# A change to a kernel

A Trainium2 kernel in raw Bass. Each change is traced through the code before it is run; then its result is given, and at the end why.

## The inputs

From the reference program:

~~~python
kernel_name = 'mk_adaln_d2_jaxref_r8_3db664'
~~~

The reference program's inputs, by name, type and shape:

~~~text
L0_attn_x: float32 [32, 256, 128]
L0_attn_Wq: float32 [128, 128]
L0_attn_Wk: float32 [32, 128]
L0_attn_Wv: float32 [32, 128]
L0_attn_Wo: float32 [128, 128]
L0_attn_E: float32 [255, 8]
L0_ffn_Wg: float32 [16, 128]
L0_ffn_W1: float32 [16, 128, 128]
L0_ffn_b1: float32 [16, 128]
L0_ffn_W2: float32 [16, 128, 128]
L0_ffn_b2: float32 [16, 128]
L0_ffn_W3: float32 [16, 128, 128]
L0_ffn_b3: float32 [16, 128]
L0_c: float32 [32, 128]
L0_wmod: float32 [128, 768]
L1_attn_W_in: float32 [512, 128]
L1_attn_conv_w: float32 [256, 1, 4]
L1_attn_conv_b: float32 [256]
L1_attn_W_x: float32 [40, 256]
L1_attn_W_dt: float32 [256, 8]
L1_attn_b_dt: float32 [256]
L1_attn_A_log: float32 [256, 16]
L1_attn_D_param: float32 [256]
L1_attn_W_out: float32 [128, 256]
L1_ffn_weight: float32 [128, 128]
L1_ffn_aux_weight1: float32 [128, 128]
L1_ffn_aux_weight2: float32 [128, 128]
L1_ffn_bias: float32 [128]
L1_c: float32 [32, 128]
L1_wmod: float32 [128, 768]
~~~

## The kernel

This version passes the check below. Parts that the changes do not touch are left out, as marked.

~~~python
from contextlib import ExitStack
import concourse.bass as bass
from concourse import mybir
F32 = mybir.dt.float32
BF16 = mybir.dt.bfloat16
I32 = mybir.dt.int32
ALU = mybir.AluOpType
ACT = mybir.ActivationFunctionType
AX_X = mybir.AxisListType.X
P = 128
B, T, D = 32, 256, 128
PAIRS = B // 2
TOK = 2 * T
TILES = TOK // P
# ... lines 15 to 25 left out
ALL_CHUNKS = CHUNKS * PAIRS
ALL_GROUPS = GROUPS * PAIRS
# ... lines 28 to 31 left out
NE, NG, TOPK, TOPG, ROUTE_SCALE = 16, 4, 4, 2, 2.5
WROWS = 32
WB = 3
BPARTS = 3
DI, NH, NS, DTR, KC = 256, 2, 16, 8, 4
DC = 16
SG = 2
BATCHES = 32
HB = 6
RING = 4
# ... lines 42 to 48 stand in the diff
    ("wo_x", (P, G * D)), ("e_shift", (QB * HD, NB * T)), ("wg_t", (P, NE)), ("w1_t", (P, NE * P)),
    ("w3_t", (P, NE * P)), ("w2_t", (P, NE * P)), ("b1_r", (1, NE * P)), ("b3_c", (P, NE)), ("b2_r", (WROWS, D)),
    ("one_of", (BPARTS, BPARTS)), ("c_t", (P, 2 * B)), ("wmod", (P, 2 * 6 * D)), ("win_t", (P, 2 * DI)),
    ("conv_w", (P, NH * KC)), ("conv_b", (P, NH)), ("wx_bc", (P, NH * 2 * NS)), ("wx_dt", (DTR, DI)),
    ("wdt_t", (DTR, DI)), ("b_dt", (P, NH)), ("a_log", (P, FETCHES * SG)), ("d_par", (P, NH)),
    ("wout_t", (P, NH * D)), ("ffn_w_t", (P, D)), ("ffn_a1", (P, D)), ("ffn_a2", (P, D)), ("ffn_b", (P, 1)),
    ("ident", (P, P)), ("mask_d", (P, G * QB)), ("sel_r", (P, P)), ("tie", (P, NG * NG)), ("sel_d", (P, 2 * 32)),
]
def build(nc, dram, out, q_rows, w_rows_d, dt_rows, bc_rows):
    ctx = ExitStack()
    with ctx:
# ... lines 60 to 63 left out
        bank = [ctx.enter_context(nc.psum_tensor(f"bank{k}", [P, 512], F32)) for k in range(8)]
# ... lines 65 to 84 left out
        ident = sb("ident", [P, P])
# ... lines 86 to 96 left out
        w_sb = ke[96:128, 1536:2048]
# ... lines 98 to 105 left out
        x_a = sb("x_a", [P, TILES, D])
# ... lines 107 to 125 left out
        w_bc = sb("w_bc", [P, WB, TOK])
        y_b = sb("y_b", [P, TOK])
        xn_s = y_b[:, :].rearrange("p (t d) -> p t d", t=TILES)
        x_b = sb("x_b", [P, 2, TILES, D])
# ... lines 130 to 159 left out
        we = sb("we", [P, TILES, WROWS])
        def ln_buffers(name, xn, s_done):
            return dict(st=sb("st_" + name, [P, TILES, 6]), mv=sb("mv_" + name, [P, TILES, 2]), sd=sb("sd_" + name, [P, TILES]),
                        rstd=sb("rstd_" + name, [P, TILES]), nw=sb("nw_" + name, [P, TILES]), xn=xn,
                        s_st=sem(name + "_st"), s_mv=sem(name + "_mv"), s_nw=sem(name + "_nw"), s_rstd=sem(name + "_rstd"),
                        s_xn=sem(name + "_xn"), s_tr=sem(name + "_tr"), s_h=s_done)
        a_h, b_h, n_h, f_h = sem("a_h"), sem("b_h"), sem("n_h"), sem("f_h")
        LN_A = ln_buffers("a", xn_a, a_h)
        LN_B = ln_buffers("b", xn_b, b_h)
        LN_S = ln_buffers("n", xn_s, n_h)
        LN_F = ln_buffers("f", xn_f, f_h)
# ... lines 171 to 177 left out
        ffn_w_t, ffn_a1, ffn_a2, ffn_m1 = (x_b[:, 0, k, :] for k in range(4))
# ... lines 179 to 184 left out
        loads = [("wq_t", flat(wq_t)), ("wk_t", flat(wk_t)), ("wv_t", flat(wv_t)), ("c_t", c_t), ("wmod", wmod),
                 ("conv_w", flat(conv_w)), ("conv_b", flat(conv_b)), ("wx_dt", wx_dt), ("wdt_t", wdt_t), ("b_dt", flat(b_dt)),
                 ("a_log", flat(neg_a)), ("d_par", flat(d_par)), ("ffn_w_t", ffn_w_t), ("ffn_a1", ffn_a1),
                 ("ffn_a2", ffn_a2), ("ffn_b", flat(ffn_b)), ("ident", flat(ident))]
# ... lines 189 to 195 left out
        with nc.Block() as block:
# ... lines 197 to 201 left out
            def _(pool):
                nc.gpsimd.memset(we[:, :, :], 0.0)
# ... lines 204 to 220 left out
            def _(act):
# ... lines 222 to 225 left out
                for k in range(NH):
                    nc.scalar.activation(w_dtx[:, k, :], bank[1 + k][:, 0:DI], ACT.Copy)
                act.wait_ge(s_m1, 1)
                nc.scalar.activation(ffn_m1, bank[3][:, 0:D], ACT.Copy).then_inc(s_m1c, 1)
                act.wait_ge(s_wc, 1)
                nc.scalar.activation(ffn_w[:, :], bank[4][:, 0:D], ACT.Copy)
            @block.vector
            def _(dve):
                nc.vector.memset(ones, 1.0)
                dve.wait_ge(loaded, LOADED)
                nc.vector.tensor_scalar(conv_b[:, :], conv_b[:, :], 0.5, None, ALU.mult)
                dve.wait_ge(s_nega, 1)
                nc.vector.tensor_scalar(neg_a[:, :], neg_a[:, :], -1.0, None, ALU.mult)
                dve.wait_ge(s_mod, 1)
                n = 0
                for m in range(12):
# ... lines 242 to 246 left out
                    else:
                        nc.vector.tensor_scalar(sgn, src, 0.0, 2.0, ALU.is_ge, ALU.mult).then_inc(s_modv, 1)
                        nc.vector.tensor_scalar(mod[:, m, :], src, -1.0, None, ALU.mult).then_inc(s_modv, 1)
# ... lines 250 to 255 left out
                        nc.vector.scalar_tensor_tensor(mod[:, m, :], sgn, -1.0, mod[:, m, :], ALU.add, ALU.mult).then_inc(s_modv, 1)
# ... lines 257 to 260 left out
        q_out = sem("q_out")
# ... lines 262 to 264 left out
        a_s, a_max, a_exp, a_t, a_tc, a_pv, a_ao, a_inv, a_dg, a_r, a_on = (
            sem("a_" + n) for n in ("s", "max", "exp", "t", "tc", "pv", "ao", "inv", "dg", "r", "on"))
        a_wo, a_y, a_back, a_res = (sem("a_" + n) for n in ("wo", "y", "back", "res"))
        m_logit, m_exp, m_ch, m_wt, m_cp, m_out = (sem("m_" + n) for n in ("logit", "exp", "ch", "wt", "cp", "out"))
        m_in = [sem(f"m_in{k}") for k in range(WB)]
        m_g, m_t, m_a, m_u, m_b, m_p, m_w2 = (sem("m_" + n) for n in ("g", "t", "a", "u", "b", "p", "w2"))
        b_y, b_back, b_x = sem("b_y"), sem("b_back"), sem("b_x")
# ... lines 272 to 279 left out
        f_o, f_y, f_bk, f_x3, f_m, f_t, f_g, f_x = (sem("f_" + n) for n in ("o", "y", "bk", "x3", "m", "t", "g", "x"))
        o_out = [sem(f"o_out{k}") for k in range(2)]
        loaded_e, b2_done = sem("loaded_e"), sem("b2_done")
        def scale_of(m, p, b):
            return mod[:, m, 2 * p + b:2 * p + b + 1]
        def half(ap, b):
            return ap[:, b * T:(b + 1) * T]
        def tile(ap, t):
            return ap[:, t * P:(t + 1) * P]
# ... lines 289 to 297 stand in the diff
        def chunk_due(lag, st):
            n, rest = divmod(st - lag, 4)
            return n if rest == 0 and 0 <= n < ALL_CHUNKS else None
        def group_due(lag, st):
            n, rest = divmod(st - lag, GROUP_STEPS)
# ... lines 303 to 309 stand in the diff
            return (p, BATCH_AT.index(rest)) if rest in BATCH_AT and 0 <= p < PAIRS else None
        def groups_valued(st):
            return max(0, min(ALL_GROUPS, (st - 1 - VALUES) // GROUP_STEPS + 1))
        def ln_stats_vector(dve, L, x, p):
            if p:
                dve.wait_ge(L["s_xn"], p)
            for t in range(TILES):
                last = nc.vector.bn_stats(L["st"][:, t, :], x[:, t, :])
            last.then_inc(L["s_st"], 1)
            dve.wait_ge(L["s_st"], p + 1)
# ... lines 320 to 327 stand in the diff
            nc.gpsimd.tensor_scalar(v, L["mv"][:, :, 1], EPS, None, ALU.add).then_inc(L["s_nw"], 1)
            pool.wait_ge(L["s_nw"], n + 1)
            nc.gpsimd.tensor_scalar(y.bitcast(I32), v.bitcast(I32), -0.5, float(ROOT_SEED), ALU.mult, ALU.add).then_inc(L["s_nw"], 1)
            n += 2
            for k in range(ROOT_STEPS):
                pool.wait_ge(L["s_nw"], n)
                nc.gpsimd.tensor_tensor(t, v, y, ALU.mult).then_inc(L["s_nw"], 1)
                pool.wait_ge(L["s_nw"], n + 1)
                nc.gpsimd.tensor_tensor(t, t, y, ALU.mult).then_inc(L["s_nw"], 1)
# ... lines 337 to 361 stand in the diff
            for t in range(TILES):
                last = nc.tensor.transpose(tile(dst, t), L["xn"][:, t, :], ident[:, :])
            last.then_inc(L["s_tr"], 1)
        def ln_out_scalar(act, L, p, shift, scale, src, h):
            act.wait_ge(L["s_tr"], p + 1)
            for b in range(2):
                last = nc.scalar.activation(half(h, b), half(src, b), ACT.Identity, bias=scale_of(shift, p, b),
# ... lines 369 to 373 left out
            last.then_inc(done, 1)
        def back_tensor(y, dst, done):
            for t in range(TILES):
                last = nc.tensor.transpose(tile(dst, t), tile(y, t), ident[:, :])
            last.then_inc(done, 1)
        def a_turned_tensor(pe, p, st):
            if groups_valued(st):
# ... lines 381 to 389 stand in the diff
            ln_out_scalar(act, LN_A, p, SA, CA, bank[3], h_a)
        def a_keys_tensor(pe, p):
            pe.wait_ge(a_h, p + 1)
            nc.tensor.matmul(bank[3][96:128, :], wk_t[:, :], h_a[:, :], start=True, stop=True).then_inc(a_k, 1)
        def a_keys_scalar(act, p):
            act.wait_ge(a_k, p + 1)
            if p >= 2:
                for q in range(PIECES):
                    act.wait_ge(ke_in[q], 32 * (p - 1))
            nc.scalar.activation(k_t[p % 2], bank[3][96:128, :], ACT.Copy).then_inc(a_kc, 1)
# ... lines 400 to 404 left out
        def a_values_in_scalar(act, p):
# ... lines 406 to 408 left out
            nc.scalar.activation(v_s[:, p % 2, :, :], bank[3][:, 0:TILES * KROWS].rearrange("p (t c) -> p t c", t=TILES),
                                 ACT.Copy).then_inc(a_vc, 1)
# ... lines 411 to 415 left out
        def a_query_scalar(act, p):
            act.wait_ge(a_q, p + 1)
            nc.scalar.activation(q_tok[:, :, :], tokens(bank[3]), ACT.Copy, scale=(1.0 / HD) ** 0.5).then_inc(a_qc, 1)
        def a_store_sync(sp, p):
# ... lines 420 to 424 left out
            sp.dma_start(q_rows.rearrange("(t q) c -> q t c", q=P), q_tok[:, :, :]).then_inc(q_out, 16)
        def a_scatter_sync(sp, p, b, k):
            sp.wait_ge(q_out, 16 * (p + 1))
# ... lines 428 to 477 left out
        def a_turn_tensor(pe, n):
# ... lines 479 to 481 left out
            for kh in range(2):
                for k in range(2):
                    last = nc.tensor.transpose(tile(bank[2], 2 * kh + k), probs[:, n % 2, k, kh * P:(kh + 1) * P], ident[:, :])
            last.then_inc(a_t, 1)
        def a_turn_scalar(act, n):
# ... lines 487 to 490 left out
            nc.scalar.activation(probs_t[:, :, i0:i0 + 2, :].rearrange("p k i c -> p k (i c)"),
                                 bank[2][:, :].rearrange("p (k c) -> p k c", k=2), ACT.Copy).then_inc(a_tc, 1)
        def a_values_tensor(pe, n):
            p, g = divmod(n, GROUPS)
            pe.wait_ge(a_tc, CPG * (n + 1))
            if n:
                pe.wait_ge(a_on, n)
            if g == 0:
# ... lines 499 to 511 stand in the diff
                    last = nc.tensor.matmul(
                        bank[3][32 * r:32 * r + 32, :].rearrange("p (i g a) -> p i g a", g=G, a=QB),
                        v_s[:, p % 2, 2 * (g // 2) + kh, :], pt[:, kh, :, :, :, r], start=(kh == 0), stop=(kh == 1))
            last.then_inc(a_pv, 1)
        def a_values_scalar(act, n):
            act.wait_ge(a_pv, n + 1)
            if n:
                act.wait_ge(a_on, n)
            nc.scalar.activation(ao_raw[:, :], bank[3][:, :], ACT.Copy).then_inc(a_ao, 1)
        def a_inverse_vector(dve, n):
# ... lines 522 to 527 left out
            nc.vector.tensor_tensor(dg[:, :, :], rinv[:, cols].unsqueeze(2).broadcast_to([P, BPG, G * QB]),
                                    mask_d[:, :].unsqueeze(1).broadcast_to([P, BPG, G * QB]), ALU.mult).then_inc(a_dg, 1)
# ... lines 530 to 534 left out
        def a_scale_vector(dve, n):
            dve.wait_ge(a_r, n + 1)
            if n >= 2 and n % 2 == 0:
                dve.wait_ge(a_wo, n // 2)
            cols = slice(BPG * (n % 2), BPG * (n % 2 + 1))
            nc.vector.tensor_tensor(ao[:, cols, :, :].rearrange("p i g a -> p (i g a)"), ao_raw[:, :], bank[3][:, :],
# ... lines 541 to 546 stand in the diff
            last.then_inc(a_wo, 1)
        def a_out_scalar(act, p, b):
            act.wait_ge(a_wo, 2 * p + b + 1)
            nc.scalar.activation(half(y_a, b), half(bank[3], b), ACT.Identity, bias=0.0, scale=scale_of(GA, p, b)).then_inc(a_y, 1)
        def a_back_tensor(pe, p):
            pe.wait_ge(a_y, 2 * p + 2)
            back_tensor(y_a, bank[3], a_back)
        def a_end_vector(dve, p):
            dve.wait_ge(a_back, p + 1)
            dve.wait_ge(xr_in, 16 * (p + 1))
            if p >= 2:
                dve.wait_ge(b_x, p - 1)
            nc.vector.tensor_tensor(x1[:, p % 2, :, :], x_res[:, :, :], tokens(bank[3]), ALU.add).then_inc(a_res, 1)
        def b_stats_vector(dve, p):
            dve.wait_ge(a_res, p + 1)
            ln_stats_vector(dve, LN_B, x1[:, p % 2, :, :], p)
        def b_turned_tensor(pe, p):
            pe.wait_ge(a_res, p + 1)
            ln_tensor(pe, LN_B, bank[3], p)
        def b_norm_scalar(act, p):
            act.wait_ge(a_back, p + 1)
            ln_norm_scalar(act, LN_B, x1[:, p % 2, :, :], p)
        def b_turned_scalar(act, p):
            if p >= 2:
                act.wait_ge(m_u, NE * (p - 1))
            ln_out_scalar(act, LN_B, p, SB, CB, bank[3], h_b[:, p % 2, :])
# ... lines 573 to 577 left out
        def m_logits_scalar(act, p):
            act.wait_ge(m_logit, p + 1)
            if p:
                act.wait_ge(m_ch, ROUTE_STEPS * p)
            nc.scalar.activation(gate[:, :, :].rearrange("p t e -> p (t e)"), bank[3][:, 0:TILES * NE], ACT.Exp,
                                 scale=-1.0).then_inc(m_exp, 1)
        def m_route_vector(dve, p, k):
# ... lines 585 to 588 left out
            if ROUTE_STEPS * p + k:
                dve.wait_ge(m_ch, ROUTE_STEPS * p + k)
# ... lines 591 to 606 left out
            elif k == 4:
                nc.vector.tensor_tensor(ties[:, :, :, :].rearrange(flat_g), ties[:, :, :, :].rearrange(flat_g),
                                        tie[:, :].unsqueeze(1).broadcast_to([P, TILES, NG * NG]), ALU.mult).then_inc(m_ch, 1)
# ... lines 610 to 615 left out
            elif k == 8:
                nc.vector.tensor_tensor(masked[:, :, :].rearrange(flat_e, g=NG), score[:, :, :].rearrange(flat_e, g=NG), open_,
                                        ALU.mult).then_inc(m_ch, 1)
# ... lines 619 to 634 left out
            elif k == 14:
                nc.vector.scalar_tensor_tensor(equal[:, :, :], prefix[:, :, :], TOPK + 0.5, equal[:, :, :], ALU.is_lt,
                                               ALU.mult).then_inc(m_ch, 1)
            elif k == 15:
                nc.vector.tensor_tensor(picked[:, :, :], picked[:, :, :], equal[:, :, :], ALU.add).then_inc(m_ch, 1)
            elif k == 16:
                nc.vector.tensor_tensor(picked[:, :, :], picked[:, :, :], score[:, :, :], ALU.mult).then_inc(m_ch, 1)
            elif k == 17:
                nc.vector.tensor_reduce(few[:, :], picked[:, :, :], AX_X, ALU.add).then_inc(m_ch, 1)
            elif k == 18:
                nc.vector.reciprocal(few[:, :], few[:, :]).then_inc(m_ch, 1)
            elif k == 19:
# ... lines 647 to 665 stand in the diff
                for k in range(WB):
                    sp.wait_ge(m_in[k], 16 * len(range(k, NE * p, WB)))
            sp.dma_start(w_rows_d, w_sb[0:NE, :]).then_inc(m_out, 16)
        def m_fetch_sync(sp, p, e):
            n = NE * p + e
            if e == 0:
                sp.wait_ge(m_out, 16 * (p + 1))
            if n >= WB:
                sp.wait_ge(m_p, n - WB + 1)
# ... lines 675 to 689 stand in the diff
            nc.tensor.matmul(bank[4][:, :], w1_t[:, e, :], h_b[:, p % 2, :], start=False, stop=True).then_inc(m_g, 1)
        def m_tanh_scalar(act, p, e):
            n = NE * p + e
            act.wait_ge(m_g, n + 1)
            if n >= 2:
                act.wait_ge(m_a, n - 1)
            nc.scalar.activation(th[:, n % 2, :], bank[4][:, :], ACT.Tanh, scale=0.5).then_inc(m_t, 1)
        def m_silu_vector(dve, p, e):
            n = NE * p + e
            dve.wait_ge(m_t, n + 1)
            if n >= 3:
                dve.wait_ge(m_w2, n - 2)
            nc.vector.scalar_tensor_tensor(zh[:, n % 3, :], th[:, n % 2, :], 1.0, bank[4][:, :], ALU.add, ALU.mult).then_inc(m_a, 1)
# ... lines 703 to 705 left out
        def m_up_vector(dve, p, e):
# ... lines 707 to 709 left out
            nc.vector.scalar_tensor_tensor(zh[:, n % 3, :], bank[4][:, :], b3_c[:, e:e + 1], zh[:, n % 3, :],
                                           ALU.add, ALU.mult).then_inc(m_b, 1)
        def m_weigh_gpsimd(pool, p, e):
            n = NE * p + e
            pool.wait_ge(m_b, n + 1)
            pool.wait_ge(m_in[n % WB], 16 * (n // WB + 1))
            nc.gpsimd.tensor_tensor(zh[:, n % 3, :], zh[:, n % 3, :], w_bc[:, n % WB, :], ALU.mult).then_inc(m_p, 1)
        def m_down_tensor(pe, p, e):
            n = NE * p + e
            pe.wait_ge(m_p, n + 1)
            nc.tensor.matmul(bank[5][:, :], w2_t[:, e, :], zh[:, n % 3, :], start=False, stop=(e == NE - 1)).then_inc(m_w2, 1)
        def m_end_scalar(act, p):
            act.wait_ge(m_w2, NE * (p + 1))
# ... lines 723 to 729 stand in the diff
            if p >= 2:
                dve.wait_ge(o_out[p % 2], 16 * (p // 2))
            nc.vector.tensor_tensor(x_b[:, p % 2, :, :], x1[:, p % 2, :, :], tokens(bank[4]), ALU.add).then_inc(b_x, 1)
        def s_stats_vector(dve, p):
            dve.wait_ge(b_x, p + 1)
            ln_stats_vector(dve, LN_S, x_b[:, p % 2, :, :], p)
        def s_norm_scalar(act, p):
            act.wait_ge(b_back, p + 1)
# ... lines 738 to 743 stand in the diff
                act.wait_ge(s_dbx, BATCHES * p)
                act.wait_ge(s_da, BATCHES * p)
            ln_out_scalar(act, LN_S, p, 6 + SA, 6 + CA, bank[4], h_s)
        def s_in_x_tensor(pe, p, h):
            pe.wait_ge(n_h, p + 1)
            if h:
# ... lines 750 to 759 left out
        def s_conv_vector(dve, p, h, back):
            a, x = (ap.rearrange("p (b t) -> p b t", b=2) for ap in (acc[:, h, :], bank[6][:, :]))
            if back == 0:
# ... lines 763 to 765 left out
                nc.vector.tensor_scalar(a, x, conv_w[:, h, KC - 1:KC], None, ALU.mult).then_inc(s_cv, 1)
            elif back < KC:
                dve.wait_ge(s_cv, KC * (2 * p + h) + back)
                nc.vector.scalar_tensor_tensor(a[:, :, back:], x[:, :, 0:T - back], conv_w[:, h, KC - 1 - back:KC - back],
                                               a[:, :, back:], ALU.mult, ALU.add).then_inc(s_cv, 1)
            else:
                dve.wait_ge(s_cv, KC * (2 * p + h + 1))
                nc.vector.tensor_scalar(act_z[:, h, :], acc[:, h, :], 0.5, conv_b[:, h:h + 1], ALU.mult, ALU.add).then_inc(s_cz, 1)
# ... lines 774 to 776 left out
        def s_silu_vector(dve, p, h):
# ... lines 778 to 781 left out
            nc.vector.scalar_tensor_tensor(x_conv[:, h, :], act_t[:, h, :], 1.0, act_z[:, h, :], ALU.add, ALU.mult).then_inc(s_xc, 1)
# ... lines 783 to 787 left out
        def s_zgate_vector(dve, p, h):
# ... lines 789 to 791 left out
            nc.vector.scalar_tensor_tensor(z_gate[:, h, :], gz_t[:, h, :], 1.0, bank[7][:, :], ALU.add, ALU.mult).then_inc(s_zg, 1)
# ... lines 793 to 811 left out
        def s_rows_scalar(act, p):
# ... lines 813 to 815 left out
            nc.scalar.activation(bc_sb, bank[6][96:128, :], ACT.Copy).then_inc(s_bcc, 1)
# ... lines 817 to 822 left out
        def s_soft_vector(dve, p, k):
# ... lines 824 to 828 left out
            elif k == 1:
                nc.vector.scalar_tensor_tensor(sp_u[:, :, :], sp_u[:, :, :], 1.0, sp_e[:, :, :], ALU.subtract,
                                               ALU.subtract).then_inc(s_spv, 1)
            elif k == 2:
                dve.wait_ge(s_spr, NH * (p + 1))
                nc.vector.tensor_tensor(sp_r[:, :, :], sp_r[:, :, :], sp_u[:, :, :], ALU.subtract).then_inc(s_spv, 1)
            else:
# ... lines 836 to 839 left out
                else:
                    dve.wait_ge(s_dt, 4 * p + 2 * h + 1)
                    nc.vector.tensor_tensor(dt_x[:, h, :], dt_s[:, h, :], x_conv[:, h, :], ALU.mult).then_inc(s_dt, 1)
# ... lines 843 to 858 left out
        def s_rows_in_sync(sp, p):
            sp.wait_ge(bc_out, 16 * (p + 1))
            for k in range(2 * SG):
                sp.dma_start(bc[:, k, :], bc_rows[8 * k:8 * k + 8, :].unsqueeze(1).broadcast_to([8, DC, TOK])).then_inc(bc_in, 16)
# ... lines 863 to 894 left out
        def s_input_gpsimd(pool, p, m):
# ... lines 896 to 903 left out
            nc.gpsimd.tensor_tensor(hb[at % HB], ring[n % RING][:, 1, :], bc[:, s, :], ALU.mult).then_inc(s_dbx, 1)
        def s_scan_vector(dve, p, m):
# ... lines 906 to 908 left out
            nc.vector.tensor_tensor_scan(hb[at % HB], bank[6][:, :], hb[at % HB], 0.0, ALU.mult, ALU.add).then_inc(s_h, 1)
        def s_read_gpsimd(pool, p, m):
            at = BATCHES * p + m
            pool.wait_ge(s_h, at + 1)
            nc.gpsimd.tensor_tensor(hb[at % HB], hb[at % HB], bc[:, SG + batch(m)[2], :], ALU.mult).then_inc(s_hc, 1)
# ... lines 914 to 925 left out
        def s_end_vector(dve, p, h):
            dve.wait_ge(s_y, BATCHES // 2 * p + BATCHES // 4 * (h + 1))
            nc.vector.scalar_tensor_tensor(z_gate[:, h, :], z_gate[:, h, :], 0.5, bank[7][:, :], ALU.mult, ALU.mult).then_inc(s_g, 1)
            dve.wait_ge(s_g, 2 * p + h + 1)
            nc.vector.scalar_tensor_tensor(z_gate[:, h, :], x_conv[:, h, :], d_par[:, h:h + 1], z_gate[:, h, :],
                                           ALU.mult, ALU.add).then_inc(s_yv, 1)
# ... lines 932 to 936 left out
        def f_out_scalar(act, p):
            act.wait_ge(f_o, p + 1)
            if p:
                act.wait_ge(f_bk, 2 * p)
            gate_scalar(bank[7], y_f, p, 6 + GA, f_y)
        def f_back_tensor(pe, p, st):
# ... lines 943 to 949 stand in the diff
            nc.vector.tensor_tensor(x_b[:, p % 2, :, :], x_b[:, p % 2, :, :], tokens(bank[3]), ALU.add).then_inc(f_x3, 1)
# ... lines 951 to 959 stand in the diff
                act.wait_ge(f_m, p)
            ln_out_scalar(act, LN_F, p, 6 + SB, 6 + CB, bank[3], h_f)
        def f_mix_tensor(pe, p):
            pe.wait_ge(f_h, p + 1)
            nc.tensor.matmul(bank[3][:, :], ffn_w[:, :], h_f[:, :], start=True, stop=True).then_inc(f_m, 1)
        def f_mix_scalar(act, p):
            act.wait_ge(f_m, p + 1)
            nc.scalar.activation(y_f[:, :], bank[3][:, :], ACT.Tanh, bias=ffn_b[:, :]).then_inc(f_t, 1)
            act.wait_ge(f_t, p + 1)
# ... lines 969 to 976 stand in the diff
            nc.vector.tensor_tensor(x_b[:, p % 2, :, :], x_b[:, p % 2, :, :], tokens(bank[3]), ALU.add).then_inc(f_x, 1)
        def f_store_sync(sp, p):
            sp.wait_ge(f_x, p + 1)
            sp.dma_start(out[p].rearrange("(t q) d -> q t d", q=P), x_b[:, p % 2, :, :]).then_inc(o_out[p % 2], 16)
        def step_sync(sp, st):
            p = due(-96, st)
            if p is not None:
                if p:
                    sp.wait_ge(a_xn, p)
                sp.dma_start(x_a[:, :, :], x_pair(p)).then_inc(xa_in, 16)
# ... lines 987 to 996 left out
            if p is not None:
                a_store_sync(sp, p)
            for b, k, at in ((0, 0, -22), (0, 1, 4), (1, 0, 37), (1, 1, 69)):
                p = due(at, st)
                if p is not None:
                    a_scatter_sync(sp, p, b, k)
# ... lines 1003 to 1026 stand in the diff
            at = batch_due(1, st)
            if at is not None and at[1] % 4 >= 2:
# ... lines 1029 to 1035 stand in the diff
            n = chunk_due(0, st)
            if n is not None:
# ... lines 1038 to 1051 stand in the diff
                a_turn_tensor(pe, n)
            n = group_due(VALUES, st)
            if n is not None:
                a_values_tensor(pe, n)
            n = group_due(41, st)
            if n is not None:
                a_inverse_tensor(pe, n)
# ... lines 1059 to 1063 left out
                a_turned_tensor(pe, p, st)
            p = due(-40, st)
            if p is not None:
                a_keys_tensor(pe, p)
            p = due(-36, st)
            if p is not None:
                a_values_in_tensor(pe, p)
# ... lines 1071 to 1128 stand in the diff
                s_decay_scalar(act, *at)
            at = expert_due(1, st)
            if at is not None:
                m_tanh_scalar(act, *at)
            n = chunk_due(8, st)
            if n is not None:
                a_turn_scalar(act, n)
            n = chunk_due(2, st)
            if n is not None:
                a_exp_scalar(act, n)
# ... lines 1139 to 1144 stand in the diff
            p = due(-38, st)
            if p is not None:
                a_keys_scalar(act, p)
            p = due(-34, st)
            if p is not None:
                a_values_in_scalar(act, p)
# ... lines 1151 to 1209 stand in the diff
            at = batch_due(1, st)
            if at is not None:
                s_scan_vector(dve, *at)
            n = chunk_due(1, st)
            if n is not None:
                a_max_vector(dve, n)
            at = expert_due(4, st)
            if at is not None:
                m_up_vector(dve, *at)
            at = expert_due(2, st)
# ... lines 1220 to 1223 left out
                a_inverse_vector(dve, n)
            n = group_due(43, st)
            if n is not None:
                a_scale_vector(dve, n)
            p = due(-76, st)
            if p is not None:
                dve.wait_ge(xa_in, 16 * (p + 1))
# ... lines 1231 to 1287 stand in the diff
            at = batch_due(3, st)
            if at is not None:
                s_read_gpsimd(pool, *at)
            at = expert_due(6, st)
            if at is not None:
                m_weigh_gpsimd(pool, *at)
            at = batch_due(-3, st)
            if at is not None:
                s_input_gpsimd(pool, *at)
# ... lines 1297 to 1320 stand in the diff
            dve.wait_ge(b1_step, 1)
            nc.vector.tensor_tensor(b1_f, b1_f, b1_p, ALU.subtract).then_inc(b1_step, 1)
            dve.wait_ge(b1_step, 2)
            nc.vector.tensor_copy(b1_m, b1_f).then_inc(b1_step, 1)
            dve.wait_ge(b1_step, 3)
            nc.vector.tensor_tensor(b1_f, b1_f, b1_m, ALU.subtract).then_inc(b1_step, 1)
            dve.wait_ge(b1_step, 4)
            nc.vector.tensor_copy(b1_l, b1_f).then_inc(b1_step, 1)
            dve.wait_ge(b1_step, 5)
            for k, part in enumerate((b1_p, b1_m, b1_l)):
                nc.vector.tensor_scalar(part, part, one_of[:, k:k + 1], None, ALU.mult).then_inc(b1_step, 1)
# ... lines 1332 to 1336 left out
        a_xn = LN_A["s_xn"]
        with nc.Block() as block:
            @block.sync
            def _(sp):
                for st in range(FIRST, LAST + 1):
# ... lines 1342 to 1349 left out
                sp.wait_ge(o_out[0], 16 * (PAIRS // 2))
                sp.wait_ge(o_out[1], 16 * (PAIRS // 2))
            @block.gpsimd
            def _(pool):
                for st in range(FIRST, LAST + 1):
                    step_gpsimd(pool, st)
            @block.tensor
            def _(pe):
                for st in range(FIRST, LAST + 1):
# ... lines 1359 to 1365 left out
            def _(act):
                for st in range(FIRST, LAST + 1):
                    step_scalar(act, st)
            @block.vector
            def _(dve):
                for st in range(FIRST, LAST + 1):
                    if st == 0:
                        dve.wait_ge(loaded_e, 16 * EARLY)
                    if st == 160:
                        dve.wait_ge(loaded_late, 16 * (len(late_loads) - EARLY))
                        nc.vector.tensor_scalar(b2_r, b2_r, 2.0, None, ALU.mult).then_inc(b2_done, 1)
                    step_vector(dve, st)
def kernel(**inputs):
# ... lines 1379 to 1395 left out
    b2 = np.zeros((WROWS, D), one)
# ... lines 1397 to 1405 left out
    arrays = {
# ... lines 1407 to 1417 left out
        "ffn_a2": f["L1_ffn_aux_weight2"], "ffn_b": f["L1_ffn_bias"][:, None], "ident": np.eye(P, dtype=one),
# ... lines 1419 to 1426 left out
    out = nc.dram_tensor("out", (PAIRS, TOK, D), F32, kind="ExternalOutput").ap()
# ... lines 1428 to 1434 left out
~~~

## The check

Each version is built for the chip and then run in the instruction-level simulator with its race detector on. The run must end, and the outputs must be finite and agree with the reference within bounds. A version can fail by a data race, a semaphore race, a deadlock, NaN or inf, wrong values, a read of memory that it has not written, or a refusal by the build. The simulator fills memory that was never written with NaN and refuses most reads of bytes that still belong to an earlier tile.

## Change 1, to the kernel above

~~~diff
--- before.py
+++ after.py
@@ -42,7 +42,7 @@
 FETCHES = DI // DC
 ROOT_SEED = 0x5F3759DF
 ROOT_STEPS = 3
-ROOT_MARKS = 1 + 4 * ROOT_STEPS
+ROOT_MARKS = 3 + 4 * ROOT_STEPS
 SA, CA, GA, SB, CB, GB = range(6)
 IN_SHAPES = [
     ("x", (PAIRS, TOK, D)), ("wq_t", (P, P)), ("wk_t", (P, KROWS)), ("wv_t", (P, KROWS)),
@@ -289,9 +289,10 @@
         def tokens(ap):
             return ap.rearrange("p (t d) -> p t d", t=TILES)
         STEPS = 4 * CHUNKS
-        EXPERT, SCAN, ROUTE_STEPS = 192, 352, 21
+        ROUTE_STEPS, ROUTE, EXPERT, EVERY = 21, 164, 192, 8
+        IN_X, SCAN, END, TURNED_S = 345, 384, 482, 3
         GROUP_STEPS, VALUES = 4 * CPG, 37
-        FIRST, LAST = -100, STEPS * (PAIRS - 1) + 510
+        FIRST, LAST = -100, STEPS * (PAIRS - 1) + 534
         def due(at, st):
             p, rest = divmod(st - at, STEPS)
             return p if rest == 0 and 0 <= p < PAIRS else None
@@ -303,7 +304,7 @@
             return n if rest == 0 and 0 <= n < ALL_GROUPS else None
         def expert_due(lag, st):
             p, rest = divmod(st - EXPERT - lag, STEPS)
-            return (p, rest // 6) if rest % 6 == 0 and rest // 6 < NE and 0 <= p < PAIRS else None
+            return (p, rest // EVERY) if rest % EVERY == 0 and 0 <= p < PAIRS else None
         BATCH_AT = [21 * m // 8 for m in range(BATCHES)]
         def batch_due(lag, st):
             p, rest = divmod(st - SCAN - lag, STEPS)
@@ -320,8 +321,8 @@
             for t in range(TILES):
                 last = nc.vector.bn_aggr(L["mv"][:, t, :], L["st"][:, t, :])
             last.then_inc(L["s_mv"], 1)
-        def ln_root_gpsimd(pool, L, p, offset=False):
-            v, y, t, n = L["sd"][:, :], L["rstd"][:, :], L["nw"][:, :], (ROOT_MARKS + 2 * offset) * p
+        def ln_root_gpsimd(pool, L, p):
+            v, y, t, n = L["sd"][:, :], L["rstd"][:, :], L["nw"][:, :], ROOT_MARKS * p
             pool.wait_ge(L["s_mv"], p + 1)
             if p:
                 pool.wait_ge(L["s_xn"], p)
@@ -337,25 +338,17 @@
                 pool.wait_ge(L["s_nw"], n + 2)
                 nc.gpsimd.tensor_scalar(t, t, -0.5, 1.5, ALU.mult, ALU.add).then_inc(L["s_nw"], 1)
                 pool.wait_ge(L["s_nw"], n + 3)
-                last = k == ROOT_STEPS - 1 and not offset
-                nc.gpsimd.tensor_tensor(y, y, t, ALU.mult).then_inc(L["s_rstd"] if last else L["s_nw"], 1)
+                nc.gpsimd.tensor_tensor(y, y, t, ALU.mult).then_inc(L["s_nw"], 1)
                 n += 4
-            if offset:
-                pool.wait_ge(L["s_nw"], n)
-                nc.gpsimd.tensor_tensor(t, y, L["mv"][:, :, 0], ALU.mult).then_inc(L["s_nw"], 1)
-                pool.wait_ge(L["s_nw"], n + 1)
-                nc.gpsimd.tensor_scalar(t, t, -1.0, None, ALU.mult).then_inc(L["s_rstd"], 1)
+            pool.wait_ge(L["s_nw"], n)
+            nc.gpsimd.tensor_tensor(t, y, L["mv"][:, :, 0], ALU.mult).then_inc(L["s_nw"], 1)
+            pool.wait_ge(L["s_nw"], n + 1)
+            nc.gpsimd.tensor_scalar(t, t, -1.0, None, ALU.mult).then_inc(L["s_rstd"], 1)
         def ln_norm_scalar(act, L, x, p):
             act.wait_ge(L["s_rstd"], p + 1)
             for t in range(TILES):
                 last = nc.scalar.activation(L["xn"][:, t, :], x[:, t, :], ACT.Identity, bias=L["nw"][:, t:t + 1],
                                             scale=L["rstd"][:, t:t + 1])
-            last.then_inc(L["s_xn"], 1)
-        def ln_norm_gpsimd(pool, L, x, p):
-            pool.wait_ge(L["s_rstd"], p + 1)
-            for t in range(TILES):
-                last = nc.gpsimd.tensor_scalar(L["xn"][:, t, :], x[:, t, :], L["mv"][:, t, 0:1], L["rstd"][:, t:t + 1],
-                                               ALU.subtract, ALU.mult)
             last.then_inc(L["s_xn"], 1)
         def ln_tensor(pe, L, dst, p):
             pe.wait_ge(L["s_xn"], p + 1)
@@ -381,9 +374,11 @@
                 pe.wait_ge(a_on, groups_valued(st))
             if p:
                 pe.wait_ge(a_y, 2 * p - 1)
-            if p >= 4:
-                pe.wait_ge(f_x3, p - 3)
             ln_tensor(pe, LN_A, bank[3], p)
+        def a_norm_scalar(act, p):
+            if p:
+                act.wait_ge(q_out, 16 * p)
+            ln_norm_scalar(act, LN_A, x_a, p)
         def a_turned_scalar(act, p):
             if p:
                 act.wait_ge(a_q, p)
@@ -499,13 +494,13 @@
                 pe.wait_ge(a_vc, p + 1)
                 if p:
                     pe.wait_ge(m_exp, p)
+            if g == 1 and p:
+                pe.wait_ge(m_cp, p)
             if g == 2:
                 pe.wait_ge(a_qc, min(p + 2, PAIRS))
                 pe.wait_ge(a_y, 2 * p + 1)
-                if p >= 3:
-                    pe.wait_ge(f_x3, p - 2)
             if g == 3 and p >= 3:
-                pe.wait_ge(f_x, p - 2)
+                pe.wait_ge(f_t, p - 2)
             pt = probs_t[:, :, :, :].rearrange("p k i (a g r) -> p k i g a r", g=G, r=H // G)
             for kh in range(2):
                 for r in range(H // G):
@@ -541,6 +536,8 @@
                                     ALU.mult).then_inc(a_on, 1)
         def a_out_tensor(pe, p, b):
             pe.wait_ge(a_on, GROUPS * p + 2 * (b + 1))
+            if b and p >= 3:
+                pe.wait_ge(f_x, p - 2)
             for g in range(G):
                 last = nc.tensor.matmul(half(bank[3], b).rearrange("p (i a) -> p i a", a=QB), wo_x[:, g, :], ao[:, :, g, :],
                                         start=(g == 0), stop=(g == G - 1))
@@ -647,19 +644,19 @@
                 nc.vector.tensor_scalar(few[:, :], few[:, :], 0.5 * ROUTE_SCALE, None, ALU.mult).then_inc(m_ch, 1)
             else:
                 nc.vector.tensor_tensor(we[:, :, 0:NE], picked[:, :, :], few_e, ALU.mult).then_inc(m_ch, 1)
-        def m_weights_tensor(pe, p):
+        def m_weights_tensor(pe, p, st):
             pe.wait_ge(m_ch, ROUTE_STEPS * (p + 1))
-            if p:
-                pe.wait_ge(b_y, p)
+            if groups_valued(st):
+                pe.wait_ge(a_on, groups_valued(st))
             for t in range(TILES):
-                last = nc.tensor.transpose(tile(bank[5], t)[0:WROWS, :], we[:, t, :], ident[:, :])
+                last = nc.tensor.transpose(tile(bank[3], t)[0:WROWS, :], we[:, t, :], ident[:, :])
             last.then_inc(m_wt, 1)
         def m_weights_scalar(act, p):
             act.wait_ge(m_wt, p + 1)
             if p:
-                act.wait_ge(m_w2, NE * p)
+                act.wait_ge(m_w2, NE * (p - 1) + 1)
                 act.wait_ge(m_out, 16 * p)
-            nc.scalar.activation(w_sb, bank[5][0:WROWS, :], ACT.Copy).then_inc(m_cp, 1)
+            nc.scalar.activation(w_sb, bank[3][0:WROWS, :], ACT.Copy).then_inc(m_cp, 1)
         def m_store_sync(sp, p):
             sp.wait_ge(m_cp, p + 1)
             if p:
@@ -675,15 +672,19 @@
             sp.dma_start(w_bc[:, n % WB, :], w_rows_d[e:e + 1, :].broadcast_to([P, TOK])).then_inc(m_in[n % WB], 16)
         def m_bias_tensor(pe, p):
             pe.wait_ge(m_cp, p + 1)
-            if p == 0:
+            if p:
+                pe.wait_ge(b_y, p)
+            else:
                 pe.wait_ge(b2_done, 1)
             nc.tensor.matmul(bank[5][:, :], b2_r, w_sb, start=True, stop=False)
         def m_gate_tensor(pe, p, e):
             n = NE * p + e
             if e == 0:
                 pe.wait_ge(b_h, p + 1)
-                if p:
-                    pe.wait_ge(n_h, p)
+            if e == 1 and p:
+                pe.wait_ge(b_x, p)
+            if e == TURNED_S and p:
+                pe.wait_ge(n_h, p)
             if n:
                 pe.wait_ge(m_b, n)
             nc.tensor.matmul(bank[4][:, :], b1_p[:, e * P:(e + 1) * P], ones, start=True, stop=False)
@@ -723,7 +724,7 @@
             gate_scalar(bank[5], y_b, p, GB, b_y)
         def m_back_tensor(pe, p):
             pe.wait_ge(b_y, p + 1)
-            pe.wait_ge(m_b, NE * (p + 1))
+            pe.wait_ge(m_b, min(NE * (p + 1) + 1, NE * PAIRS))
             back_tensor(y_b, bank[4], b_back)
         def m_end_vector(dve, p):
             dve.wait_ge(b_back, p + 1)
@@ -738,6 +739,7 @@
             ln_norm_scalar(act, LN_S, x_b[:, p % 2, :, :], p)
         def s_turned_tensor(pe, p):
             pe.wait_ge(b_x, p + 1)
+            pe.wait_ge(m_b, min(NE * (p + 1) + TURNED_S, NE * PAIRS))
             ln_tensor(pe, LN_S, bank[4], p)
         def s_turned_scalar(act, p):
             if p:
@@ -943,7 +945,6 @@
             pe.wait_ge(f_y, p + 1)
             if groups_valued(st):
                 pe.wait_ge(a_on, groups_valued(st))
-            pe.wait_ge(a_y, min(2 * (p + 3) + 1, 2 * PAIRS))
             back_tensor(y_f, bank[3], f_bk)
         def f_res_vector(dve, p):
             dve.wait_ge(f_bk, 2 * p + 1)
@@ -951,9 +952,11 @@
         def f_stats_vector(dve, p):
             dve.wait_ge(f_x3, p + 1)
             ln_stats_vector(dve, LN_F, x_b[:, p % 2, :, :], p)
-        def f_turned_tensor(pe, p, st):
-            if groups_valued(st):
-                pe.wait_ge(a_on, groups_valued(st))
+        def f_norm_scalar(act, p):
+            act.wait_ge(f_bk, 2 * p + 1)
+            ln_norm_scalar(act, LN_F, x_b[:, p % 2, :, :], p)
+        def f_turned_tensor(pe, p):
+            pe.wait_ge(f_x3, p + 1)
             ln_tensor(pe, LN_F, bank[3], p)
         def f_turned_scalar(act, p):
             if p:
@@ -969,8 +972,10 @@
             for b in range(2):
                 last = nc.scalar.activation(half(y_f, b), half(y_f, b), ACT.Identity, bias=0.0, scale=scale_of(6 + GB, p, b))
             last.then_inc(f_g, 1)
-        def f_end_tensor(pe, p):
+        def f_end_tensor(pe, p, st):
             pe.wait_ge(f_g, p + 1)
+            if groups_valued(st):
+                pe.wait_ge(a_on, groups_valued(st))
             back_tensor(y_f, bank[3], f_bk)
         def f_end_vector(dve, p):
             dve.wait_ge(f_bk, 2 * p + 2)
@@ -1003,24 +1008,20 @@
             p = due(181, st)
             if p is not None:
                 m_store_sync(sp, p)
-            p = due(184, st)
-            if p is not None:
-                for e in range(WB):
-                    m_fetch_sync(sp, p, e)
-            at = expert_due(8, st)
-            if at is not None and at[1] + WB < NE:
-                m_fetch_sync(sp, at[0], at[1] + WB)
-            p = due(332, st)
+            at = expert_due(-8, st)
+            if at is not None:
+                m_fetch_sync(sp, *at)
+            p = due(IN_X + 21, st)
             if p is not None:
                 s_rows_sync(sp, p)
+            p = due(IN_X + 23, st)
+            if p is not None:
+                s_rows_in_sync(sp, p)
             for h in range(NH):
-                p = due(336 + 2 * h, st)
+                p = due(IN_X + 25 + 2 * h, st)
                 if p is not None:
                     s_store_sync(sp, p, h)
-            p = due(339, st)
-            if p is not None:
-                s_rows_in_sync(sp, p)
-            p = due(340, st)
+            p = due(IN_X + 28, st)
             if p is not None:
                 for n in range(RING):
                     s_fetch_sync(sp, p, n)
@@ -1029,7 +1030,7 @@
                 n = batch(at[1])[0] + RING
                 if n < FETCHES:
                     s_fetch_sync(sp, at[0], n)
-            p = due(506, st)
+            p = due(END + 44, st)
             if p is not None:
                 f_store_sync(sp, p)
         def step_tensor(pe, st):
@@ -1038,14 +1039,14 @@
                 a_scores_tensor(pe, n)
             at = expert_due(0, st)
             if at is not None:
-                if at[1] == 0:
-                    m_bias_tensor(pe, at[0])
                 m_gate_tensor(pe, *at)
             at = expert_due(3, st)
             if at is not None:
                 m_up_tensor(pe, *at)
             at = expert_due(9, st)
             if at is not None:
+                if at[1] == 0:
+                    m_bias_tensor(pe, at[0])
                 m_down_tensor(pe, *at)
             n = chunk_due(7, st)
             if n is not None:
@@ -1071,58 +1072,58 @@
             p = due(-32, st)
             if p is not None:
                 a_query_tensor(pe, p)
-            for b, at in ((0, 76), (1, 140)):
+            p = due(524, st)
+            if p is not None:
+                f_end_tensor(pe, p, st)
+            for b, at in ((0, 76), (1, 142)):
                 p = due(at, st)
                 if p is not None:
                     a_out_tensor(pe, p, b)
-            p = due(144, st)
+            p = due(146, st)
             if p is not None:
                 a_back_tensor(pe, p)
-            p = due(156, st)
+            p = due(157, st)
             if p is not None:
                 b_turned_tensor(pe, p)
-            p = due(160, st)
+            p = due(161, st)
             if p is not None:
                 m_logits_tensor(pe, p)
             p = due(178, st)
             if p is not None:
-                m_weights_tensor(pe, p)
-            p = due(295, st)
+                m_weights_tensor(pe, p, st)
+            p = due(EXPERT + 16 * EVERY + 5, st)
             if p is not None:
                 m_back_tensor(pe, p)
-            p = due(307, st)
+            p = due(EXPERT + 18 * EVERY + 5, st)
             if p is not None:
                 s_turned_tensor(pe, p)
             for h in range(NH):
-                p = due(311 + 5 * h, st)
+                p = due(IN_X + 5 * h, st)
                 if p is not None:
                     s_in_x_tensor(pe, p, h)
             for h in range(NH):
-                p = due(324 + 2 * h, st)
+                p = due(IN_X + 13 + 2 * h, st)
                 if p is not None:
                     s_step_tensor(pe, p, h)
-            p = due(329, st)
+            p = due(IN_X + 18, st)
             if p is not None:
                 s_rows_tensor(pe, p)
             for h in range(NH):
-                p = due(331 + 5 * h, st)
+                p = due(IN_X + 20 + 5 * h, st)
                 if p is not None:
                     s_in_z_tensor(pe, p, h)
-            p = due(448, st)
+            p = due(END, st)
             if p is not None:
                 f_out_tensor(pe, p)
-            p = due(464, st)
+            p = due(492, st)
             if p is not None:
                 f_back_tensor(pe, p, st)
-            p = due(492, st)
-            if p is not None:
-                f_turned_tensor(pe, p, st)
-            p = due(496, st)
+            p = due(508, st)
+            if p is not None:
+                f_turned_tensor(pe, p)
+            p = due(511, st)
             if p is not None:
                 f_mix_tensor(pe, p)
-            p = due(501, st)
-            if p is not None:
-                f_end_tensor(pe, p)
         def step_scalar(act, st):
             at = batch_due(0, st)
             if at is not None:
@@ -1139,6 +1140,9 @@
             n = group_due(39, st)
             if n is not None:
                 a_values_scalar(act, n)
+            p = due(-68, st)
+            if p is not None:
+                a_norm_scalar(act, p)
             p = due(-42, st)
             if p is not None:
                 a_turned_scalar(act, p)
@@ -1151,59 +1155,62 @@
             p = due(-30, st)
             if p is not None:
                 a_query_scalar(act, p)
-            for b, at in ((0, 78), (1, 142)):
+            for b, at in ((0, 78), (1, 144)):
                 p = due(at, st)
                 if p is not None:
                     a_out_scalar(act, p, b)
-            p = due(153, st)
+            p = due(155, st)
             if p is not None:
                 b_norm_scalar(act, p)
-            p = due(157, st)
+            p = due(159, st)
             if p is not None:
                 b_turned_scalar(act, p)
-            p = due(162, st)
+            p = due(163, st)
             if p is not None:
                 m_logits_scalar(act, p)
-            p = due(179, st)
+            p = due(180, st)
             if p is not None:
                 m_weights_scalar(act, p)
-            p = due(293, st)
+            p = due(EXPERT + 16 * EVERY + 3, st)
             if p is not None:
                 m_end_scalar(act, p)
-            p = due(304, st)
+            p = due(EXPERT + 18 * EVERY + 1, st)
             if p is not None:
                 s_norm_scalar(act, p)
-            p = due(309, st)
+            p = due(EXPERT + 18 * EVERY + 6, st)
             if p is not None:
                 s_turned_scalar(act, p)
             for h in range(NH):
-                p = due(316 + 5 * h, st)
+                p = due(IN_X + 5 + 5 * h, st)
                 if p is not None:
                     s_conv_scalar(act, p, h)
             for h in range(NH):
-                p = due(326 + h, st)
+                p = due(IN_X + 15 + h, st)
                 if p is not None:
                     s_step_scalar(act, p, h)
-            p = due(328, st)
+            p = due(IN_X + 17, st)
             if p is not None:
                 s_exp_scalar(act, p)
-            p = due(330, st)
+            p = due(IN_X + 19, st)
             if p is not None:
                 s_log_scalar(act, p)
-            p = due(331, st)
+            p = due(IN_X + 20, st)
             if p is not None:
                 s_rows_scalar(act, p)
             for h in range(NH):
-                p = due(333 + 5 * h, st)
+                p = due(IN_X + 22 + 5 * h, st)
                 if p is not None:
                     s_z_scalar(act, p, h)
-            p = due(449, st)
+            p = due(END + 1, st)
             if p is not None:
                 f_out_scalar(act, p)
-            p = due(494, st)
+            p = due(509, st)
             if p is not None:
                 f_turned_scalar(act, p)
-            p = due(498, st)
+            p = due(502, st)
+            if p is not None:
+                f_norm_scalar(act, p)
+            p = due(512, st)
             if p is not None:
                 f_mix_scalar(act, p)
         def step_vector(dve, st):
@@ -1231,57 +1238,57 @@
                 ln_stats_vector(dve, LN_A, x_a, p)
                 if p == 0:
                     b1_parts_vector(dve)
-            p = due(146, st)
+            p = due(148, st)
             if p is not None:
                 a_end_vector(dve, p)
-            p = due(147, st)
+            p = due(149, st)
             if p is not None:
                 b_stats_vector(dve, p)
             for k in range(ROUTE_STEPS):
-                p = due(164 + k // 2, st)
+                p = due(ROUTE + k // 2, st)
                 if p is not None:
                     m_route_vector(dve, p, k)
-            p = due(297, st)
+            p = due(EXPERT + 16 * EVERY + 6, st)
             if p is not None:
                 m_end_vector(dve, p)
-            p = due(298, st)
+            p = due(EXPERT + 16 * EVERY + 7, st)
             if p is not None:
                 s_stats_vector(dve, p)
             for h in range(NH):
                 for k in range(KC + 1):
-                    p = due(312 + 5 * h + k, st)
+                    p = due(IN_X + 1 + 5 * h + k, st)
                     if p is not None:
                         s_conv_vector(dve, p, h, k)
             for h in range(NH):
-                p = due(318 + 5 * h, st)
+                p = due(IN_X + 7 + 5 * h, st)
                 if p is not None:
                     s_silu_vector(dve, p, h)
             for h in range(NH):
-                p = due(327 + h, st)
+                p = due(IN_X + 16 + h, st)
                 if p is not None:
                     s_relu_vector(dve, p, h)
             for k in range(7):
-                p = due(330 + k, st)
+                p = due(IN_X + 19 + k, st)
                 if p is not None:
                     s_soft_vector(dve, p, k)
-            p = due(333, st)
+            p = due(IN_X + 22, st)
             if p is not None:
                 s_zero_vector(dve, p)
             for h in range(NH):
-                p = due(335 + 5 * h, st)
+                p = due(IN_X + 24 + 5 * h, st)
                 if p is not None:
                     s_zgate_vector(dve, p, h)
-            for h, at in ((0, 403), (1, 446)):
+            for h, at in ((0, SCAN + 51), (1, SCAN + 94)):
                 p = due(at, st)
                 if p is not None:
                     s_end_vector(dve, p, h)
-            p = due(466, st)
+            p = due(494, st)
             if p is not None:
                 f_res_vector(dve, p)
-            p = due(467, st)
+            p = due(495, st)
             if p is not None:
                 f_stats_vector(dve, p)
-            p = due(503, st)
+            p = due(526, st)
             if p is not None:
                 f_end_vector(dve, p)
         def step_gpsimd(pool, st):
@@ -1297,24 +1304,15 @@
             p = due(-74, st)
             if p is not None:
                 ln_root_gpsimd(pool, LN_A, p)
-            p = due(-70, st)
-            if p is not None:
-                if p:
-                    pool.wait_ge(q_out, 16 * p)
-                ln_norm_gpsimd(pool, LN_A, x_a, p)
-            p = due(149, st)
-            if p is not None:
-                ln_root_gpsimd(pool, LN_B, p, offset=True)
-            p = due(300, st)
-            if p is not None:
-                ln_root_gpsimd(pool, LN_S, p, offset=True)
-            p = due(469, st)
+            p = due(151, st)
+            if p is not None:
+                ln_root_gpsimd(pool, LN_B, p)
+            p = due(EXPERT + 16 * EVERY + 9, st)
+            if p is not None:
+                ln_root_gpsimd(pool, LN_S, p)
+            p = due(497, st)
             if p is not None:
                 ln_root_gpsimd(pool, LN_F, p)
-            p = due(473, st)
-            if p is not None:
-                pool.wait_ge(f_bk, 2 * p + 1)
-                ln_norm_gpsimd(pool, LN_F, x_b[:, p % 2, :, :], p)
         def b1_parts_vector(dve):
             dve.wait_ge(b1_in, 32)
             nc.vector.tensor_copy(b1_p, b1_f).then_inc(b1_step, 1)
~~~

### Trace

1. Hunks in order.
- Constants: `ROOT_MARKS` 13 to 15; `EVERY = 8`, `IN_X = 345`, `SCAN = 384`, `END = 482`, `TURNED_S = 3`; `LAST` ends at +534.
- `expert_due`: spacing 6 to 8, bound on the expert index dropped.
- Layer norm: every root now forms `nw`; `ln_norm_gpsimd` is removed; LN_A and LN_F normalise on ScalarE.
- Bank 3 waits: `a_turned_tensor`, `a_values_tensor`, `a_out_tensor`, `f_back_tensor`, `f_turned_tensor`, `f_end_tensor`.
- Router weights: transposes move from bank 5 to bank 3; `m_weights_scalar` waits for less of `m_w2`.
- `m_bias_tensor` moves from lag 0 to lag 9 and takes the `b_y` wait.
- Bank 4: pair p's `m_back` and `s_turned` now sit between experts of pair p+1.
- Sync: all `m_fetch_sync` at `expert_due(-8)`; `s_rows_in_sync` before `s_store_sync`.
- The remaining hunks are new step numbers.

2. `expert_due`. `CHUNKS` is left out. Pair p waits `a_on` up to `GROUPS * p + 4`, groups 0 to 3 are named, and 16 experts at 8 fill one period if `STEPS` = 128. Without a bound, is an index of 16 possible? With 128, rest is at most 127 and 127 // 8 = 15. The line and the index agree under that value, used below (so `GROUP_STEPS` = 32). Experts now run without gaps, expert n at 192 + 8n.

3. Root counts. Per pair: the epsilon add and the seed give 2, three rounds give 12, the product with the mean gives 1; the last op raises `s_rstd`. That is 15, equal to `ROOT_MARKS`. For p = 1, n starts at 15; after the rounds n = 29, the wait is 29, then 30. `y` is final before `s_rstd`, since Pool waits `s_nw` for it before reading it. Rewrites of `mv` on VectorE and of `rstd`, `nw` on Pool wait `s_xn`, raised by ScalarE after `s_rstd`. Closed.

4. Moved normalisations. `a_norm_scalar` keeps `q_out, 16 * p`; the `x_a` reload waits `a_xn`, still `LN_A["s_xn"]`. `f_norm_scalar` keeps `f_bk, 2 * p + 1`; x_b is final because `s_rstd` follows the statistics, which wait `f_x3`. Step order: stats 495, root 497, norm 502, transpose 508, `f_turned_scalar` 509. Operands are SBUF tiles in the same form as LN_B's. Closed.

5. Bank 4 at the pair boundary, times relative to p. Gate of expert 0 of p+1 at 320, up at 323, VectorE `m_up` at 324 raising `m_b` to 16(p+1)+1. `m_back_tensor` at 325 waits exactly that. `m_end_vector` at 326 reads bank 4 and raises `b_x`; gate 1 at 328 has `pe.wait_ge(b_x, p)`, with p the next pair. Experts 1 and 2 raise `m_b` at 332 and 340. `s_turned_tensor` at 341 waits +3; ScalarE reads at 342 and raises `n_h`; gate 3 at 344 waits it. Could expert 3 be needed by the transposes? No: +3 counts experts 0, 1 and 2. The last pair is capped at `NE * PAIRS` = 256. Ordered without a cycle.

6. Bank 5 and `y_b`. The last down of p-1 is at 193, `m_end_scalar` at 195, bias of p at 201. `pe.wait_ge(b_y, p)` orders the overwrite, and bias has `start=True` ahead of down 0 in the same step. `y_b` is also `xn_s`: `s_norm_scalar` waits `b_back`, and the next `m_end_scalar` follows ScalarE's own wait on `s_tr`. Closed.

7. Weights in bank 3. The transposes run at 178, between group 0 of p+1 (written 165, last VectorE read 171) and group 1 (197). `groups_valued(178)` = (178-1-37)//32+1 = 5 for p = 0, so the fifth `a_on` is awaited. Group 1 has `pe.wait_ge(m_cp, p)`. For p = 15 there is no next group, but `m_bias_tensor` at 201 waits `m_cp` 16 on the same PE queue before the next bank 3 writer. Is `w_sb` overwritten too early? `m_w2 >= NE*(p-1)+1` means the first down of p-1 has completed; the Trainium skill's TensorE page says matmuls complete in program order, so the bias matmul that read `w_sb` is done. `m_out, 16 * p` covers the store. Closed.

8. Final layer in bank 3, seen from pair p+3. Group 2 runs 101 to 107; `f_back` at 108 waits `a_on` (three groups), VectorE reads at 110. `f_turned` at 124 waits `f_x3`; its reader at 125 feeds `f_mix` through `f_h`; tanh at 128 raises `f_t`; group 3 at 133 waits `f_t, p - 2`. `f_end` at 140 waits `a_on` for four groups (scaled at 139); VectorE reads at 142; `a_out` b=1 waits `f_x, p - 2`. Does the removed `a_y` wait in `f_back` matter? Group 2 waits `a_y, 2 * p + 1` earlier on PE, and `a_qc` for the query read. Does `a_turned` at 84 need `f_x3`? The preceding `a_out` already waited `f_x`. Closed.

9. Tail. `f_back(13)` lies at 16·128+108, after `m_bias(15)` at 16·128+73, so weights and logits are read. `f_back(14)` must follow VectorE's `f_end_vector(13)`; `s_end_vector(14, 1)` stands later on that queue and raises `s_yv`. The waits of `f_out_tensor` are left out; its operand `z_gate` is what that instruction writes, so that order follows if it waits for its operand. `LAST` covers step 526.

10. Fetches. Fetch n at 184+8n waits `m_p, n - 2`, which Pool raises near 174+8n; it loads slot n % 3, weighed at 198+8n. The last fetch of p is at 304 and the store for p+1 at 309 waits all `m_in` counts. The queue never waits for its own later item. Closed.

11. `s_rows_in_sync` waits only `bc_out`. Does it overwrite `bc` while `s_read_gpsimd` of p-1 reads it, now that `s_store_sync` comes later? `s_end_vector(p-1, 1)` at 350 waits all 16p `s_y`, the sums fed by the products that raise `s_hc`. VectorE then runs `s_silu` of p at 352 and 357, which makes `x_conv`, the apparent source of the rows copied to `bc_sb` and then `bc_rows`. The middle waits are left out, but the data dependence points the right way.

12. Scan phase. Items from `s_in_x` to `s_zgate` move by 34 and the scan by 32: rows 366, stores 370 and 372, first fetches 373, scan 384. Last Pool read of p-1 is 340, before `s_in_x` at 345. x_b slot p%2 lives 326 to 526 and is reused at 582 behind `o_out`. No wait on the printed lines points to a later step of its own chain.

13. Weighing. Counts, bank 3 and bank 4 hand-offs and tail cases all close. The riskiest new access is the router transpose into bank 3, closed by `pe.wait_ge(m_cp, p)` in group 1 and by `m_bias_tensor` for the last pair. The residual risk lies in left-out aliases and waits. The forecast is a pass.

Verdict before the run: it passes the check (chance of passing: 86 in 100).

### Result

The version passed the check.

## Why change 1 passed

A near version deadlocked:

~~~text
DeadlockException: Deadlock detected!
simulate(): machine quiescent with 25 timeline(s) still parked — deadlock:
  Core 0: PE waits for DVE, DVE waits for PE.
  Core 0: PE is stuck at I-10235 (Matmult, kernel.py:542): f_x (Sem236) is 0 and must be >= 1. DVE I-27303 (TensorTensor, kernel.py:982) would add 1, but comes 288 instructions after I-26839, where DVE is stuck; 15 more instructions would add to it.
  Core 0: DVE is stuck at I-26839 (TensorReduce, kernel.py:461): a_s (Sem163) is 100 and must be >= 101. PE I-10248 (Matmult, kernel.py:455) would add 1, but comes 11 instructio
~~~

From that version to this one:

~~~diff
--- before.py
+++ after.py
@@ -537,6 +537,6 @@
         def a_out_tensor(pe, p, b):
             pe.wait_ge(a_on, GROUPS * p + 2 * (b + 1))
-            if b and p >= 2:
-                pe.wait_ge(f_x, p - 1)
+            if b and p >= 3:
+                pe.wait_ge(f_x, p - 2)
             for g in range(G):
                 last = nc.tensor.matmul(half(bank[3], b).rearrange("p (i a) -> p i a", a=QB), wo_x[:, g, :], ao[:, :, g, :],
~~~

The place where the near version broke is the bank 3 hand-off from the final layer to the second output projection. `a_out_tensor` with b = 1 overwrites half of bank 3 while `f_end_vector` must first read the transposes of `f_end_tensor`. On pair p's clock, pair p-3 reaches `f_end_tensor` at 524 - 384 = 140 and `f_end_vector` at 526 - 384 = 142. The projection is also at 142, and on PE it follows that transpose. So `pe.wait_ge(f_x, p - 2)` asks for pair p-3's mark, whose PE producer has already been issued.

The near version asked for `f_x, p - 1` from p = 2 on. For p = 2 the projection stands at 256 + 142 = 398, while pair 0 raises `f_x` only at 526, after a transpose at 524 on the blocked PE queue. The message agrees: PE has `f_x` at 0 and needs 1, and DVE needs `a_s` at 101. That mark belongs to chunk 100, whose scores PE would issue at 400, behind the blocked matmul.

The rule comes from the code and the message: a wait on an in-order queue must not need work issued later on that queue. Bank 4 holds likewise: `m_back_tensor` and `s_turned_tensor` wait for the experts issued before them, and `b_x` and `n_h` hold back experts 1 and 3.

On a chip. No chip run of this version is shown, and a pass in the simulator leaves that open.

The trace in hindsight. The forecast was right. Step 8 decided it: it put `f_end` at 140 ahead of the projection at 142, with `f_x, p - 2` as the wait, though it asked about overwriting rather than deadlock. Step 8 has one false phrase: "The preceding `a_out` already waited `f_x`". The nearest one, at 76, has b = 0 and no such wait; the b = 1 call of the pair before did. The 84 there is on left-out lines. Step 12 is too broad where it moves all items from `s_in_x` to `s_zgate` by 34: `s_rows_in_sync` moves from 339 to 368, by 29, and the first fetches from 340 to 373, by 33. The other recounted numbers hold. Step 2 inferred the period, since `CHUNKS` is left out; chunk 100 in the near version's message fits it. Step 9's waits of `f_out_tensor` and step 11's middle waits were left out; the pass shows no fault there in the simulator.

To carry over. When a pipelined kernel adds a wait from one pair's work on another's, put both on one step clock and check that everything the awaited count needs on the waiting queue is issued before the wait.
